# A change to a kernel

A Trainium2 kernel in raw Bass. Each change is traced through the code before it is run; then its result is given, and at the end why.

## The inputs

The reference program's inputs, by name, type and shape:

~~~text
x: float32 [32, 128, 2048]
cond_128: float32 [32, 128]
fside_S_0: float32 [128]
L0_cond_weight: float32 [128, 32, 9]
L0_cond_c_weight: float32 [128, 128]
L1_cond_W0: float32 [128, 128]
L1_cond_b0: float32 [128]
L1_cond_W1: float32 [128, 128]
L1_cond_b1: float32 [128]
L1_cond_W2: float32 [128, 8]
L1_cond_b2: float32 [8]
L1_cond_weight: float32 [8, 128, 128, 1]
L1_cond_bias_k: float32 [8, 128]
L2_cond_W0: float32 [128, 128]
L2_cond_b0: float32 [128]
L2_cond_W1: float32 [128, 128]
L2_cond_b1: float32 [128]
L2_cond_W2: float32 [128, 8]
L2_cond_b2: float32 [8]
L2_cond_weight: float32 [8, 128, 128, 1]
L2_cond_bias_k: float32 [8, 128]
L3_cond_weight: float32 [128, 32, 9]
L3_cond_c_weight: float32 [128, 128]
~~~

## The kernel

This version passes the check below. Parts that the changes do not touch are left out, as marked.

~~~python
from contextlib import ExitStack
import concourse.bass as bass
from concourse import mybir
F32 = mybir.dt.float32
F32R = mybir.dt.float32r
ALU = mybir.AluOpType
ACT = mybir.ActivationFunctionType
AX = mybir.AxisListType
N, C, L = 32, 128, 2048
G = 4
GC = C // G
TAPS, PAD = 9, 4
PH = C // GC
S = L // PH
JB = 3
SLOTS = PH * JB + PH - 1
FIRST = PH - 1
K = 8
D = 128
DMA = 16
RELAY = G * DMA
ATT = 2 * K
BIAS = 2 * G + 1
def conditioned_residual_kernel(nc, x, cond, side, conv0_w, ctx0_w, mix1, mix2, conv3_w, ctx3_w, out):
    ctx = ExitStack()
    with ctx:
        def sb(name, shape, dt=F32):
            return ctx.enter_context(nc.sbuf_tensor(name, shape, dt))
        def sem(name):
            return ctx.enter_context(nc.semaphore(name))
        x_in = [sb(f"x_in{i}", [C, L]) for i in range(2)]
        x_phase = sb("x_phase", [C, PH, S])
        x_tap = sb("x_tap", [C, G, S])
        x_hi = [sb(f"x_hi{i}", [C, G, S + 2], F32R) for i in range(2)]
        x_lo = [sb(f"x_lo{i}", [C, G, S + 2], F32R) for i in range(2)]
# ... lines 36 to 48 left out
        mix1_w = sb("mix1_w", [C, K, C])
# ... lines 50 to 56 left out
        att_tab = sb("att_tab", [C, N, ATT])
# ... lines 58 to 61 left out
        ident = sb("ident", [C, C])
        ones = sb("ones", [GC, C])
# ... lines 64 to 67 left out
        conv3_in = o0[:, 1248:1248 + GC * TAPS].rearrange("o (c k) -> o c k", k=TAPS)
        side_rep = [o0[0:1, 1536:2048], z_phase[0:1, 3, :]]
# ... lines 70 to 72 left out
        ctx_in = [z3[:, 128 * l:128 * l + 128] for l in range(2)]
        condT = z3[:, 256:256 + N]
        cond_in = z3[0:N, 288:416]
        ctx_rep = [o1[:, 512 * l:512 * l + 512] for l in range(2)]
        side_in = sb("side_in", [1, C])[:, :]
        mlp_w = [[o1[:, 1024 + 256 * l + 128 * m:1152 + 256 * l + 128 * m] for m in range(2)] for l in range(2)]
        mlp_b = [[o1[:, 1536 + 2 * l + m:1537 + 2 * l + m] for m in range(2)] for l in range(2)]
        key_w = [o1[:, 1544 + K * l:1544 + K * l + K] for l in range(2)]
        key_b = [o1[0:1, 1560 + K * l:1560 + K * l + K] for l in range(2)]
        bias_k = [o1[0:K, 1576 + 128 * l:1704 + 128 * l] for l in range(2)]
# ... lines 83 to 87 left out
        att = [soft[:, 16 + K * l:16 + K * l + K] for l in range(2)]
# ... lines 89 to 92 left out
        spread = sb("spread", [N, N, 2 * K])
        mix2_in = y_phase[:, :, :].rearrange("c p s -> c (p s)")[:, 0:K * C].rearrange("o (k i) -> o k i", i=C)
        ps = ctx.enter_context(nc.psum_tensor("ps", [C, 8, 512], F32))
        conv_w_in = [sem(f"conv_w_in{l}") for l in range(2)]
        ctx_w_in = [sem(f"ctx_w_in{l}") for l in range(2)]
        cond_arrived = sem("cond_arrived")
        side_arrived = sem("side_arrived")
        mlp_w_arrived = sem("mlp_w_arrived")
        mlp_arrived = sem("mlp_arrived")
        mix1_arrived = sem("mix1_arrived")
        mix2_arrived = sem("mix2_arrived")
        ident_step = sem("ident_step")
# ... lines 105 to 108 left out
        taps_lo_done = [sem(f"taps_lo_done{l}") for l in range(2)]
        condT_psum = sem("condT_psum")
        condT_done = sem("condT_done")
        ctxT_psum = [sem(f"ctxT_psum{l}") for l in range(2)]
        ctx_rep_done = [sem(f"ctx_rep_done{l}") for l in range(2)]
        bias_psum = [sem(f"bias_psum{l}") for l in range(2)]
        bias_tab_done = sem("bias_tab_done")
        hidden_psum = sem("hidden_psum")
        hidden_done = sem("hidden_done")
# ... lines 118 to 120 left out
        att_step = sem("att_step")
        spread_done = sem("spread_done")
        attT_psum = sem("attT_psum")
        attT_done = sem("attT_done")
        att_tab_psum = sem("att_tab_psum")
        att_tab_done = sem("att_tab_done")
# ... lines 127 to 130 left out
        mix2T_psum = sem("mix2T_psum")
        mix2T_done = sem("mix2T_done")
        halo_done = sem("halo_done")
        x_loaded = [sem(f"x_loaded{i}") for i in range(2)]
        x_phased = sem("x_phased")
        x_relaid = sem("x_relaid")
        x_split = sem("x_split")
        conv0_done = sem("conv0_done")
        y_evac = sem("y_evac")
# ... lines 140 to 154 left out
        def wait(eng, s, value):
            if not isinstance(value, int) or value > 0:
                eng.wait_ge(s, value)
# ... lines 158 to 160 left out
            def has(self, d):
                return not isinstance(self.half, int) or 0 <= self.i + d < N
            def at(self, i):
                return isinstance(self.half, int) and self.i == i
            def par(self, d):
                return (self.parity + d) % 2
            def pair(self, d):
                return self.half + (self.parity + d) // 2
        LOOP = (2, (N - 4) // 2)
        def steps(eng, one):
            for i in range(2 * LOOP[0]):
                one(Step(i // 2, i % 2) if i else first)
            with eng.Fori(LOOP[0], LOOP[1]) as half:
                one(Step(half, 0))
                one(Step(half, 1))
            for i in range(2 * LOOP[1], N + 2):
                one(Step(i // 2, i % 2))
        first = Step(0, 0)
        def window_bank(l, j):
            return (j, (4, 5, 7)[j])[l]
# ... lines 181 to 183 left out
        def _(sp):
            def count(value):
                return value if isinstance(value, int) else sp.snap(sp.to_reg(value))
            def load_x(t, d):
                b, read = count(t.i + d), count(t.i + d - 1)
                src = x[b]
                wait(sp, x_phased, read)
                sp.dma_start(x_in[t.par(d)][:, :], src).then_inc(x_loaded[t.par(d)], DMA)
            def relay_x(t, d):
                b = t.i + d
                written, read = count(b + 1), 0 if t is first and d == 0 else count(x_splits(b - 1))
                wait(sp, x_split, read)
                wait(sp, x_phased, written)
                for g in range(G):
                    sp.dma_start(x_tap[:, g, :], x_phase[GC * g:GC * g + GC, :, :]).then_inc(x_relaid, DMA)
            def relay_y(t):
                read, written = count(2 * t.i), [count(G * t.i + g + 1) for g in range(G)]
                wait(sp, y_split, read)
                for g in range(G):
                    wait(sp, y_evac, written[g])
                    sp.dma_start(y_phase[GC * g:GC * g + GC, :, :], y_tap[:, g, :]).then_inc(y_relaid, DMA)
            def relay_z(t):
                written, read = count(2 * t.i), count(2 * (t.i - 1))
                wait(sp, z_evac, written)
                wait(sp, z_split, read)
                for g in range(G):
                    sp.dma_start(z_tap[:, g, :], z_phase[GC * g:GC * g + GC, :, :]).then_inc(z_relaid, DMA)
            def store(t):
                b, written = count(t.i - 3), count(G * PH * (t.i - 2))
                dst = out[b]
                wait(sp, out_evac, written)
                sp.dma_start(dst, out_sb[t.par(-3)][:, :]).then_inc(out_stored[t.par(-3)], DMA)
            def one(t):
                if t.has(1):
                    relay_x(t, 1)
                if t.has(3):
                    load_x(t, 3)
                if t.has(-3):
                    store(t)
                if t.has(0):
                    relay_y(t)
                if t.has(-1):
                    relay_z(t)
            sp.dma_start(conv0_in, conv0_w).then_inc(conv_w_in[0], DMA)
            load_x(first, 0)
            load_x(first, 1)
            relay_x(first, 0)
            load_x(first, 2)
            sp.dma_start(mix1_w[:, :, :], mix1[6].rearrange("k o i -> o k i")).then_inc(mix1_arrived, DMA)
            sp.wait_ge(mix2T_psum, 2)
            steps(sp, one)
            b = N - 1
            for g in range(G):
                sp.wait_ge(out_evac, G * PH * b + PH * (g + 1))
                sp.dma_start(out[b, GC * g:GC * g + GC, :], out_sb[b % 2][GC * g:GC * g + GC, :])\
                  .then_inc(out_stored[b % 2], DMA)
            sp.wait_ge(out_stored[0], DMA * (N // 2))
            sp.wait_ge(out_stored[1], DMA * (N // 2 - 1 + G))
        def pad_taps(eng, l, src, dst):
            eng.memset(dst, 0.0).then_inc(padded_step[l], 1)
            eng.wait_ge(conv_w_in[l], DMA)
            eng.wait_ge(padded_step[l], 1)
            eng.tensor_copy(dst[:, :, FIRST:FIRST + TAPS], src).then_inc(padded_step[l], 1)
            eng.wait_ge(ident_step, 2)
            eng.wait_ge(padded_step[l], 2)
            for g in range(G):
                r = slice(GC * g, GC * g + GC)
                eng.tensor_tensor(out=dst[r, :, FIRST + PAD], in0=dst[r, :, FIRST + PAD],
                                  in1=ident[r, GC * g:GC * g + GC], op=ALU.add).then_inc(padded_step[l], 1)
        def cut_windows(eng, l, src):
            eng.wait_ge(padded_step[l], 2 + G)
            for j in range(JB):
                for q in range(PH):
                    a = PH * (j - 1) - q + PAD + FIRST
                    eng.tensor_copy(windows[l][:, j, q, :].rearrange("o (c p) -> o c p", p=PH), src[:, :, a:a + PH])\
                       .then_inc(windows_cut[l], 1)
        @block.gpsimd
        def _(pool):
            pool.memset(ident[:, :], 0.0).then_inc(ident_step, 1)
            pool.wait_ge(ident_step, 1)
            pool.affine_select(out=ident[:, :], in_=ident[:, :], compare_op=ALU.not_equal, fill=1.0, base=0,
                               pattern=[[-1, C]], channel_multiplier=1).then_inc(ident_step, 1)
            pool.memset(ones[:, :], 1.0).then_inc(ident_step, 1)
            pool.memset(bias_tab[:, :, :], 0.0).then_inc(ident_step, 1)
            for l, m in enumerate((mix1, mix2)):
                pool.dma_start(mlp_b[l][0], m[1].rearrange("(c a) -> c a", a=1)).then_inc(mlp_arrived, DMA)
                pool.dma_start(mlp_b[l][1], m[3].rearrange("(c a) -> c a", a=1)).then_inc(mlp_arrived, DMA)
                pool.dma_start(key_w[l], m[4]).then_inc(mlp_arrived, DMA)
                pool.dma_start(key_b[l], m[5].rearrange("(a k) -> a k", a=1)).then_inc(mlp_arrived, DMA)
                pool.dma_start(bias_k[l], m[7]).then_inc(mlp_arrived, DMA)
            for buf in x_hi + x_lo + z_hi + z_lo:
                pool.memset(buf[:, :, 0:S + 2:S + 1].bitcast(F32), 0.0).then_inc(halo_done, 1)
            pad_taps(pool, 1, conv3_in, padded3)
            cut_windows(pool, 1, padded3)
        HALOS = 8
        @block.scalar
        def _(act):
            def phase_x(t, d):
                b = t.i + d
                act.wait_ge(x_loaded[t.par(d)], DMA * (t.pair(d) + 1))
                wait(act, x_relaid, RELAY * b)
                act.activation(x_phase[:, :, :], x_in[t.par(d)][:, :].rearrange("c (s p) -> c p s", p=PH),
                               ACT.Copy).then_inc(x_phased, 1)
            def copy_bias(t):
                wait(act, y_evac, G * (t.i - 1))
                wait(act, z_evac, 2 * (t.i - 2))
                wait(act, out_evac, G * PH * (t.i - 3))
                act.activation(bias_cur[t.par(0)][:, :], bias_tab[:, t.i, :], ACT.Copy).then_inc(bias_done, 1)
            def evac_y(t, g):
                b = t.i
                if g == 0:
                    act.wait_ge(bias_done, b + 1)
                    wait(act, y_relaid, RELAY * b)
                act.wait_ge(conv0_done, G * b + g + 1)
                act.activation(y_tap[:, g, :], ps[:, g, :], ACT.Identity,
                               bias=bias_cur[t.par(0)][:, g:g + 1]).then_inc(y_evac, 1)
            def evac_z(t):
                b = t.i - 1
# ... lines 302 to 308 left out
            def evac_out(t):
                b = t.i - 2
                act.wait_ge(bias_done, t.i + 1)
                wait(act, out_stored[t.par(0)], DMA * t.pair(-2))
                o = out_sb[t.par(0)][:, :].rearrange("c (s p) -> c p s", p=PH)
                for g in range(G):
                    act.wait_ge(conv3_done, G * b + g + 1)
                    for q in range(PH):
                        act.activation(o[GC * g:GC * g + GC, q, :], ps[GC * q:GC * q + GC, 2 + g, :], ACT.Identity,
                                       bias=bias_cur[t.par(0)][GC * q:GC * q + GC, G + g:G + g + 1])\
                           .then_inc(out_evac, 1)
            def taps_high(l, j):
                hi, view = ((taps0_hi, "r g (o q) -> r g q o"), (taps3_hi, "r g (q o) -> r g q o"))[l]
                act.wait_ge(windows_done[l], j + 1)
                act.activation(hi[:, j, :, :].rearrange(view, q=PH),
                               ps[:, window_bank(l, j), :].rearrange("r (q g o) -> r g q o", q=PH, g=G), ACT.Copy)\
                   .then_inc(taps_hi_done[l], 1)
            def gelus(m):
                act.wait_ge(hidden_psum, m + 1)
                for l in range(2):
                    act.activation(hid[l][m], ps[:, 6, 64 + 32 * (2 * m + l):96 + 32 * (2 * m + l)], ACT.Gelu,
                                   bias=mlp_b[l][m]).then_inc(hidden_done, 1)
            def one(t):
                if t is not first:
                    copy_bias(t)
                    for g in range(G):
                        if t.has(0):
                            evac_y(t, g)
                        if g == 1 and t.has(2):
                            phase_x(t, 2)
                        if g < JB and t.at(1):
                            taps_high(1, g)
                if t.has(-1):
                    evac_z(t)
                if t.has(-2):
                    evac_out(t)
            act.dma_start(cond_in, cond).then_inc(cond_arrived, DMA)
            act.dma_start(ctx_in[0], ctx0_w).then_inc(ctx_w_in[0], DMA)
            act.dma_start(side_in, side.rearrange("(a c) -> a c", a=1)).then_inc(side_arrived, DMA)
            act.dma_start(mlp_w[0][0], mix1[0]).then_inc(mlp_w_arrived, DMA)
            act.dma_start(mlp_w[1][0], mix2[0]).then_inc(mlp_w_arrived, DMA)
            phase_x(first, 0)
            act.dma_start(ctx_in[1], ctx3_w).then_inc(ctx_w_in[1], DMA)
            act.dma_start(mlp_w[0][1], mix1[2]).then_inc(mlp_w_arrived, DMA)
            act.dma_start(mlp_w[1][1], mix2[2]).then_inc(mlp_w_arrived, DMA)
            act.dma_start(mix2_in, mix2[6].rearrange("k o i -> o k i")).then_inc(mix2_arrived, DMA)
            act.dma_start(conv3_in, conv3_w).then_inc(conv_w_in[1], DMA)
            for j in range(JB):
                taps_high(0, j)
            gelus(0)
            phase_x(first, 1)
            gelus(1)
            act.wait_ge(bias_tab_done, 2)
            copy_bias(first)
            evac_y(first, 0)
            act.wait_ge(max_done, 2)
            for l in range(2):
                act.activation(att_exp[l], ps[0:N, 6, 192 + K * l:192 + K * l + K], ACT.Exp,
                               bias=att_max[l], accum_out=att_sum[l]).then_inc(exp_done, 1)
            evac_y(first, 1)
            evac_y(first, 2)
            for h in range(2):
                act.wait_ge(mix2T_psum, h + 1)
                act.activation(mix2_wT[:, 4 * h:4 * h + 4, :].rearrange("i k o -> i (k o)"), ps[:, 4 + h, :],
                               ACT.Copy).then_inc(mix2T_done, 1)
            evac_y(first, 3)
            phase_x(first, 2)
            act.wait_ge(bias_tab_done, 3)
            steps(act, one)
        @block.vector
        def _(dve):
            def split(done, before, hi, lo, src):
                dve.tensor_copy(hi, src).then_inc(done, 1)
                dve.wait_ge(done, before + 1)
                dve.tensor_tensor(out=lo, in0=src, in1=hi.bitcast(F32), op=ALU.subtract).then_inc(done, 1)
            def split_x(t, d):
                b, p = t.i + d, t.par(d)
                dve.wait_ge(x_relaid, RELAY * (b + 1))
                wait(dve, conv0_done, G * (b - 1))
                split(x_split, x_splits(b - 1), x_hi[p][:, :, 1:S + 1], x_lo[p][:, :, 1:S + 1], x_tap[:, :, :])
            def split_y(t):
                b = t.i
                dve.wait_ge(y_relaid, RELAY * (b + 1))
                wait(dve, mix_done, PH * b)
                split(y_split, 2 * b, y_hi[:, :, :], y_lo[:, :, :], y_phase[:, :, :])
            def split_z(t):
                b, p = t.i - 2, t.par(-2)
                dve.wait_ge(z_relaid, RELAY * (b + 1))
                wait(dve, conv3_done, G * (b - 1))
                split(z_split, 2 * b, z_hi[p][:, :, 1:S + 1], z_lo[p][:, :, 1:S + 1], z_tap[:, :, :])
            def mix_matrices(t):
                b, cur = t.i, att_cur[t.par(0)]
                dve.tensor_copy(cur[:, :], att_tab[:, b, :]).then_inc(cur_done, 1)
                dve.wait_ge(cur_done, b + 1)
                wait(dve, prod_done, b)
                for k in range(K):
                    for l, (w, mat, acc) in enumerate(((mix1_w, mat1, acc1), (mix2_wT, mat2T, acc2))):
                        src, dst = (acc, mat) if k % 2 else (mat, acc)
                        if k:
                            dve.wait_ge(mats_step, 2 * K * b + 2 * (k - 1) + l + 1)
                        dve.scalar_tensor_tensor(out=dst[:, :], in0=w[:, k, :], scalar=cur[:, K * l + k:K * l + k + 1],
                                                 in1=(src if k else ident)[:, :], op0=ALU.mult, op1=ALU.add)\
                           .then_inc(mats_step, 1)
            def split_product(t):
                b = t.i - 1
                dve.wait_ge(prod_done, b + 1)
                wait(dve, mix_done, PH * b)
                split(prod_split, 2 * b, prod_hi[:, :], prod_lo[:, :], ps[:, 6, 0:C])
            def one(t):
                if t.has(-1) and not t.has(0):
                    split_product(t)
                if t.has(-2) and not t.at(N + 1):
                    split_z(t)
                if t.has(1):
                    split_x(t, 1)
                if t.has(-1) and t.has(0):
                    split_product(t)
                if t.at(1):
                    taps_low(1)
                if t.has(0):
                    mix_matrices(t)
                    split_y(t)
            def taps_low(l):
                hi, lo, view = ((taps0_hi, taps0_lo, "r g (o q) -> r g q o"),
                                (taps3_hi, taps3_lo, "r g (q o) -> r g q o"))[l]
                for j in range(JB):
                    dve.wait_ge(taps_hi_done[l], j + 1)
                    dve.tensor_tensor(out=lo[:, j, :, :].rearrange(view, q=PH),
                                      in0=ps[:, window_bank(l, j), :].rearrange("r (q g o) -> r g q o", q=PH, g=G),
                                      in1=hi[:, j, :, :].rearrange(view, q=PH).bitcast(F32), op=ALU.subtract)\
                       .then_inc(taps_lo_done[l], 1)
            def bias_columns(l):
                view = "d (g o q) -> d g q o" if l == 0 else "d (g q o) -> d g q o"
                rep = ctx_rep[l].rearrange(view, g=G, q=PH)
                srep = side_rep[l].rearrange(view, g=G, q=PH)
                dve.wait_ge(ctxT_psum[l], 1)
                dve.wait_ge(side_arrived, DMA)
                for q in range(PH):
                    dve.tensor_copy(rep[:, :, q, :], ps[:, 7, 128 * l:128 * l + 128].rearrange("d (g o) -> d g o", g=G))\
                       .then_inc(ctx_rep_done[l], 1)
                    dve.tensor_copy(srep[:, :, q, :], side_in.rearrange("d (g o) -> d g o", g=G))\
                       .then_inc(ctx_rep_done[l], 1)
            def bias_table(l):
                dve.wait_ge(bias_psum[l], 1)
                dve.wait_ge(ident_step, 4)
                dve.tensor_copy(bias_tab[:, 2 * l:2 * l + N, G * l:G * l + G],
                                ps[:, 7, 256 + 128 * l:384 + 128 * l].rearrange("c (g n) -> c n g", g=G))\
                   .then_inc(bias_tab_done, 1)
            pad_taps(dve, 0, conv0_in, padded0)
            cut_windows(dve, 0, padded0)
            dve.wait_ge(condT_psum, 1)
            dve.tensor_copy(condT, ps[:, 6, 0:N]).then_inc(condT_done, 1)
            dve.wait_ge(halo_done, HALOS)
            taps_low(0)
            for g in range(G):
                dve.wait_ge(x_relaid, RELAY)
                split(x_split, 2 * g, x_hi[0][:, g, 1:S + 1], x_lo[0][:, g, 1:S + 1], x_tap[:, g, :])
            bias_columns(0)
            bias_table(0)
            dve.wait_ge(logits_psum, 1)
            for l in range(2):
                dve.tensor_reduce(out=att_max[l], in_=ps[0:N, 6, 192 + K * l:192 + K * l + K], axis=AX.X, op=ALU.max,
                                  negate=True).then_inc(max_done, 1)
            bias_columns(1)
            bias_table(1)
            for l in range(2):
                dve.wait_ge(exp_done, l + 1)
                dve.reciprocal(att_inv[l], att_sum[l]).then_inc(att_step, 1)
                dve.wait_ge(att_step, 2 * l + 1)
                dve.tensor_scalar(att[l], att_exp[l], att_inv[l], None, ALU.mult).then_inc(att_step, 1)
            dve.wait_ge(att_step, 4)
            dve.tensor_tensor(out=spread[:, :, :],
                              in0=soft[:, 16:32].rearrange("n (a k) -> n a k", a=1).to_broadcast([N, N, 2 * K]),
                              in1=ident[0:N, 0:N].rearrange("n (m a) -> n m a", a=1).to_broadcast([N, N, 2 * K]),
                              op=ALU.mult).then_inc(spread_done, 1)
            dve.wait_ge(attT_psum, 1)
            dve.tensor_copy(attT_sb[:, :, :], ps[0:K, 6, 256:320].rearrange("k (l n) -> k l n", l=2))\
               .then_inc(attT_done, 1)
            split_x(first, 1)
            dve.wait_ge(att_tab_psum, 1)
            dve.tensor_copy(att_tab[:, :, :], ps[:, 0, :].rearrange("c (n k) -> c n k", n=N)).then_inc(att_tab_done, 1)
            dve.wait_ge(agg_psum, 1)
            dve.tensor_copy(agg[:, :, :], ps[:, 6, 320:384].rearrange("c (l n) -> c l n", l=2)).then_inc(agg_done, 1)
            dve.wait_ge(mixed_psum, 1)
            dve.wait_ge(att_tab_done, 1)
            dve.tensor_tensor(out=mixed_terms, in0=ps[:, 7, 0:N * K].rearrange("c (k n) -> c n k", k=K),
                              in1=att_tab[:, :, K:2 * K], op=ALU.mult).then_inc(mixed_step, 1)
            dve.wait_ge(mixed_step, 1)
            dve.tensor_reduce(out=mixed_sum, in_=mixed_terms, axis=AX.X, op=ALU.add).then_inc(mixed_step, 1)
            dve.wait_ge(agg_done, 1)
            for l in range(2):
                dve.wait_ge(mixed_step, 2 + l)
                dve.tensor_tensor(out=mixed_sum if l == 0 else bias_tab[:, 1:N + 1, 2 * G], in0=mixed_sum,
                                  in1=agg[:, l, :], op=ALU.add).then_inc(mixed_step if l == 0 else bias_tab_done, 1)
            dve.wait_ge(mix1_arrived, DMA)
            dve.wait_ge(mix2T_done, 2)
            mix_matrices(first)
            split_y(first)
            steps(dve, lambda t: None if t is first else one(t))
            b = N - 1
            for g in range(G):
                dve.wait_ge(z_relaid, RELAY * (b + 1))
                if g == 0:
                    dve.wait_ge(conv3_done, G * (b - 1))
                split(z_split, 2 * (b + g), z_hi[b % 2][:, g, 1:S + 1], z_lo[b % 2][:, g, 1:S + 1], z_tap[:, g, :])
        @block.tensor
        def _(pe):
# ... lines 516 to 523 left out
            def conv0_tile(t, g):
                b = t.i
                if t is first:
                    pe.wait_ge(x_split, 2 * (g + 1))
                elif g == 0:
                    pe.wait_ge(x_split, x_splits(b))
                    wait(pe, z_evac, 2 * (b - 1))
                if g == 2:
                    wait(pe, out_evac, G * PH * (b - 3) + 2 * PH)
                if t.at(1) or t.at(2) and g >= 2:
                    pe.wait_ge(y_evac, G * (b - 1) + g + 1)
                conv_tile(g, g, x_hi[t.par(0)], x_lo[t.par(0)], taps0_hi, taps0_lo, conv0_done)
            def mix(t):
                b = t.i - 1
                pe.wait_ge(y_split, 2 * b + 2)
                pe.wait_ge(prod_split, 2 * b + 2)
                for q in range(PH):
                    bank = (4, 5, 0, 1)[q]
                    if q == 0:
                        wait(pe, out_evac, G * PH * (b - 1))
                    if q == 2 and t.has(0):
                        pe.wait_ge(y_evac, G * t.i + 2)
                    for n, (w, a) in enumerate(((prod_hi, y_hi), (prod_hi, y_lo), (prod_lo, y_hi))):
                        last = pe.matmul(ps[:, bank, :], w[:, :], a[:, q, :], start=(n == 0), stop=(n == 2))
                    last.then_inc(mix_done, 1)
            def product(t):
                b = t.i - 1
                pe.wait_ge(mats_step, 2 * K * (b + 1))
                wait(pe, prod_split, 2 * b)
                pe.matmul(ps[:, 6, 0:C], mat1[:, :], mat2T[:, :], start=True, stop=True).then_inc(prod_done, 1)
            def conv3(t):
                b = t.i - 2
                if not t.at(N + 1):
                    pe.wait_ge(z_split, 2 * b + 2)
                for g in range(G):
                    if t.at(N + 1):
                        pe.wait_ge(z_split, 2 * (b + g + 1))
                    if g == 0 and t.has(0):
                        pe.wait_ge(y_evac, G * t.i + 4)
                    if g == 0 and not t.has(0):
                        wait(pe, out_evac, G * PH * b)
                    if g == 2 and t.has(-1):
                        pe.wait_ge(z_evac, 2 * (b + 1) + 1)
                    conv_tile(g, 2 + g, z_hi[t.par(0)], z_lo[t.par(0)], taps3_hi, taps3_lo, conv3_done)
            def one(t):
                for g in range(G):
                    if t.has(0) and t is not first:
                        conv0_tile(t, g)
                        if t.at(1) and g < JB:
                            tap_windows(1, g)
                    if g == 1 and t.has(-1):
                        product(t)
                if t.at(1):
                    pe.wait_ge(taps_lo_done[1], JB)
                if t.has(-1):
                    mix(t)
                if t.has(-2):
                    conv3(t)
            def tap_windows(l, j):
                pe.wait_ge(windows_cut[l], PH * (j + 1))
                if l == 1 and j == 0:
                    pe.wait_ge(mix2T_done, 2)
                if l == 1 and j == 2:
                    pe.wait_ge(bias_tab_done, 3)
                for q in range(PH):
                    last = pe.transpose(ps[:, window_bank(l, j), 128 * q:128 * q + 128], windows[l][:, j, q, :],
                                        ident[:, :])
                last.then_inc(windows_done[l], 1)
            def conv_bias(l):
                pe.wait_ge(ctx_rep_done[l], 2 * PH)
                for g in range(G):
                    o = ps[:, 7, 256 + 128 * l + N * g:256 + 128 * l + N * g + N]
                    pe.matmul(o, ctx_rep[l][:, 128 * g:128 * g + 128], condT, start=True, stop=False)
                    last = pe.matmul(o, side_rep[l][:, 128 * g:128 * g + 128], ones[0:1, 0:N], start=False, stop=True)
                last.then_inc(bias_psum[l], 1)
            def hidden(m):
                if m == 0:
                    pe.wait_ge(mlp_w_arrived, 4 * DMA)
                    pe.wait_ge(mlp_arrived, 10 * DMA)
                else:
                    pe.wait_ge(hidden_done, 2)
                for l in range(2):
                    at = 64 + 32 * (2 * m + l)
                    last = pe.matmul(ps[:, 6, at:at + 32], mlp_w[l][m], condT if m == 0 else hid[l][0],
                                     start=True, stop=True)
                last.then_inc(hidden_psum, 1)
            def logits():
                pe.wait_ge(hidden_done, 4)
                for l in range(2):
                    o = ps[0:N, 6, 192 + K * l:192 + K * l + K]
                    pe.matmul(o, hid[l][1], key_w[l], start=True, stop=False)
                    last = pe.matmul(o, ones[0:1, 0:N], key_b[l], start=False, stop=True)
                last.then_inc(logits_psum, 1)
            pe.wait_ge(ident_step, 3)
            pe.wait_ge(cond_arrived, DMA)
            pe.transpose(ps[:, 6, 0:N], cond_in, ident[0:N, 0:N]).then_inc(condT_psum, 1)
            pe.wait_ge(ctx_w_in[0], DMA)
            pe.transpose(ps[:, 7, 0:128], ctx_in[0], ident[:, :]).then_inc(ctxT_psum[0], 1)
            for j in range(JB):
                tap_windows(0, j)
            pe.wait_ge(condT_done, 1)
            hidden(0)
            pe.wait_ge(taps_lo_done[0], JB)
            conv0_tile(first, 0)
            hidden(1)
            conv_bias(0)
            conv0_tile(first, 1)
            logits()
            pe.wait_ge(ctx_w_in[1], DMA)
            pe.wait_ge(bias_tab_done, 1)
            pe.transpose(ps[:, 7, 128:256], ctx_in[1], ident[:, :]).then_inc(ctxT_psum[1], 1)
            pe.wait_ge(mix2_arrived, DMA)
            for h in range(2):
                for k in range(4):
                    last = pe.transpose(ps[:, 4 + h, 128 * k:128 * k + 128], mix2_in[:, 4 * h + k, :], ident[:, :])
                last.then_inc(mix2T_psum, 1)
            conv0_tile(first, 2)
            conv_bias(1)
            pe.wait_ge(att_step, 4)
            for l in range(2):
                last = pe.transpose(ps[0:K, 6, 256 + N * l:256 + N * l + N], att[l], ident[0:N, 0:N])
            last.then_inc(attT_psum, 1)
            pe.wait_ge(spread_done, 1)
            pe.wait_ge(y_evac, 1)
            pe.matmul(ps[:, 0, :], ones[0:N, :], spread[:, :, :].rearrange("n m k -> n (m k)"), start=True, stop=True)\
              .then_inc(att_tab_psum, 1)
            conv0_tile(first, 3)
            pe.wait_ge(attT_done, 1)
            for l in range(2):
                last = pe.matmul(ps[:, 6, 320 + N * l:320 + N * l + N], bias_k[l], attT_sb[:, l, :], start=True, stop=True)
            last.then_inc(agg_psum, 1)
            pe.wait_ge(agg_done, 1)
            pe.wait_ge(mix2T_done, 2)
            pe.wait_ge(bias_tab_done, 2)
            for k in range(K):
                last = pe.matmul(ps[:, 7, N * k:N * k + N], mix2_wT[:, k, :], agg[:, 0, :], start=True, stop=True)
            last.then_inc(mixed_psum, 1)
            pe.wait_ge(att_tab_done, 1)
            steps(pe, one)
_INS = ['x', 'cond_128', 'fside_S_0', 'L0_cond_weight', 'L0_cond_c_weight',
        'L1_cond_W0', 'L1_cond_b0', 'L1_cond_W1', 'L1_cond_b1', 'L1_cond_W2', 'L1_cond_b2', 'L1_cond_weight',
        'L1_cond_bias_k', 'L2_cond_W0', 'L2_cond_b0', 'L2_cond_W1', 'L2_cond_b1', 'L2_cond_W2', 'L2_cond_b2',
        'L2_cond_weight', 'L2_cond_bias_k', 'L3_cond_weight', 'L3_cond_c_weight']
def kernel(**inputs):
# ... lines 668 to 673 left out
    for name in _INS:
# ... lines 675 to 678 left out
        a[name] = nc.dram_tensor(f"in_{name}", v.shape, _mybir.dt.from_np(v.dtype), kind="ExternalInput").ap()
    out = nc.dram_tensor("out", (N, C, L), F32, kind="ExternalOutput").ap()
# ... lines 681 to 686 left out
~~~

## The check

Each version is built for the chip and then run in the instruction-level simulator with its race detector on. The run must end, and the outputs must be finite and agree with the reference within bounds. A version can fail by a data race, a semaphore race, a deadlock, NaN or inf, wrong values, a read of memory that it has not written, or a refusal by the build. The simulator fills memory that was never written with NaN and refuses most reads of bytes that still belong to an earlier tile. The race detector takes semaphore waits and drains, with what follows from them, as order. Queue order serves between TensorE's matmuls and transposes, except in the row-tile case below; on another engine it does not order a compute instruction's write after an earlier compute instruction's read, whatever the distance. It also counts as data races, when nothing orders them, two engines on one PSUM bank and 32-partition quadrant, reads included; two matmuls from different row tiles of one tiling mode into one bank and quadrant; and two Pool instructions in which different Q7 cores both read or both write the same 16 partitions, the cores being counted from each operand's start partition. A wait on an engine's compute instruction covers its earlier compute instructions. Most reads of SBUF or PSUM bytes last written under another tensor's name are refused, padding included.

## Change 1, to the kernel above

~~~diff
--- before.py
+++ after.py
@@ -97,8 +97,10 @@
         ctx_w_in = [sem(f"ctx_w_in{l}") for l in range(2)]
         cond_arrived = sem("cond_arrived")
         side_arrived = sem("side_arrived")
-        mlp_w_arrived = sem("mlp_w_arrived")
-        mlp_arrived = sem("mlp_arrived")
+        hidden_w_in = [sem(f"hidden_w_in{m}") for m in range(2)]
+        hidden_b_in = sem("hidden_b_in")
+        key_arrived = sem("key_arrived")
+        bias_k_in = sem("bias_k_in")
         mix1_arrived = sem("mix1_arrived")
         mix2_arrived = sem("mix2_arrived")
         ident_step = sem("ident_step")
@@ -131,6 +133,7 @@
         mix2T_psum = sem("mix2T_psum")
         mix2T_done = sem("mix2T_done")
         halo_done = sem("halo_done")
+        x0_halves = [sem(f"x0_half{h}") for h in range(2)]
         x_loaded = [sem(f"x_loaded{i}") for i in range(2)]
         x_phased = sem("x_phased")
         x_relaid = sem("x_relaid")
@@ -225,11 +228,14 @@
                 if t.has(-1):
                     relay_z(t)
             sp.dma_start(conv0_in, conv0_w).then_inc(conv_w_in[0], DMA)
-            load_x(first, 0)
+            for h in range(2):
+                sp.dma_start(x_in[0][:, h * L // 2:(h + 1) * L // 2], x[0, :, h * L // 2:(h + 1) * L // 2])\
+                  .then_inc(x0_halves[h], DMA)
+            relay_x(first, 0)
             load_x(first, 1)
-            relay_x(first, 0)
+            sp.dma_start(mix2_in, mix2[6].rearrange("k o i -> o k i")).then_inc(mix2_arrived, DMA)
+            sp.dma_start(mix1_w[:, :, :], mix1[6].rearrange("k o i -> o k i")).then_inc(mix1_arrived, DMA)
             load_x(first, 2)
-            sp.dma_start(mix1_w[:, :, :], mix1[6].rearrange("k o i -> o k i")).then_inc(mix1_arrived, DMA)
             sp.wait_ge(mix2T_psum, 2)
             steps(sp, one)
             b = N - 1
@@ -266,13 +272,15 @@
             pool.memset(ones[:, :], 1.0).then_inc(ident_step, 1)
             pool.memset(bias_tab[:, :, :], 0.0).then_inc(ident_step, 1)
             for l, m in enumerate((mix1, mix2)):
-                pool.dma_start(mlp_b[l][0], m[1].rearrange("(c a) -> c a", a=1)).then_inc(mlp_arrived, DMA)
-                pool.dma_start(mlp_b[l][1], m[3].rearrange("(c a) -> c a", a=1)).then_inc(mlp_arrived, DMA)
-                pool.dma_start(key_w[l], m[4]).then_inc(mlp_arrived, DMA)
-                pool.dma_start(key_b[l], m[5].rearrange("(a k) -> a k", a=1)).then_inc(mlp_arrived, DMA)
-                pool.dma_start(bias_k[l], m[7]).then_inc(mlp_arrived, DMA)
+                pool.dma_start(mlp_b[l][0], m[1].rearrange("(c a) -> c a", a=1)).then_inc(hidden_b_in, DMA)
+                pool.dma_start(mlp_b[l][1], m[3].rearrange("(c a) -> c a", a=1)).then_inc(hidden_b_in, DMA)
+            for l, m in enumerate((mix1, mix2)):
+                pool.dma_start(key_w[l], m[4]).then_inc(key_arrived, DMA)
+                pool.dma_start(key_b[l], m[5].rearrange("(a k) -> a k", a=1)).then_inc(key_arrived, DMA)
             for buf in x_hi + x_lo + z_hi + z_lo:
                 pool.memset(buf[:, :, 0:S + 2:S + 1].bitcast(F32), 0.0).then_inc(halo_done, 1)
+            for l, m in enumerate((mix1, mix2)):
+                pool.dma_start(bias_k[l], m[7]).then_inc(bias_k_in, DMA)
             pad_taps(pool, 1, conv3_in, padded3)
             cut_windows(pool, 1, padded3)
         HALOS = 8
@@ -280,7 +288,7 @@
         def _(act):
             def phase_x(t, d):
                 b = t.i + d
-                act.wait_ge(x_loaded[t.par(d)], DMA * (t.pair(d) + 1))
+                act.wait_ge(x_loaded[t.par(d)], DMA * (t.pair(d) + t.par(d)))
                 wait(act, x_relaid, RELAY * b)
                 act.activation(x_phase[:, :, :], x_in[t.par(d)][:, :].rearrange("c (s p) -> c p s", p=PH),
                                ACT.Copy).then_inc(x_phased, 1)
@@ -325,11 +333,14 @@
                    .then_inc(taps_hi_done[l], 1)
             def gelus(m):
                 act.wait_ge(hidden_psum, m + 1)
+                act.wait_ge(hidden_b_in, 4 * DMA)
                 for l in range(2):
                     act.activation(hid[l][m], ps[:, 6, 64 + 32 * (2 * m + l):96 + 32 * (2 * m + l)], ACT.Gelu,
                                    bias=mlp_b[l][m]).then_inc(hidden_done, 1)
             def one(t):
                 if t is not first:
+                    if t.at(1):
+                        act.wait_ge(bias_tab_done, 3)
                     copy_bias(t)
                     for g in range(G):
                         if t.has(0):
@@ -343,28 +354,26 @@
                 if t.has(-2):
                     evac_out(t)
             act.dma_start(cond_in, cond).then_inc(cond_arrived, DMA)
+            act.dma_start(mlp_w[0][0], mix1[0]).then_inc(hidden_w_in[0], DMA)
+            act.dma_start(mlp_w[1][0], mix2[0]).then_inc(hidden_w_in[0], DMA)
+            act.dma_start(mlp_w[0][1], mix1[2]).then_inc(hidden_w_in[1], DMA)
+            act.dma_start(mlp_w[1][1], mix2[2]).then_inc(hidden_w_in[1], DMA)
             act.dma_start(ctx_in[0], ctx0_w).then_inc(ctx_w_in[0], DMA)
             act.dma_start(side_in, side.rearrange("(a c) -> a c", a=1)).then_inc(side_arrived, DMA)
-            act.dma_start(mlp_w[0][0], mix1[0]).then_inc(mlp_w_arrived, DMA)
-            act.dma_start(mlp_w[1][0], mix2[0]).then_inc(mlp_w_arrived, DMA)
-            phase_x(first, 0)
-            act.dma_start(ctx_in[1], ctx3_w).then_inc(ctx_w_in[1], DMA)
-            act.dma_start(mlp_w[0][1], mix1[2]).then_inc(mlp_w_arrived, DMA)
-            act.dma_start(mlp_w[1][1], mix2[2]).then_inc(mlp_w_arrived, DMA)
-            act.dma_start(mix2_in, mix2[6].rearrange("k o i -> o k i")).then_inc(mix2_arrived, DMA)
-            act.dma_start(conv3_in, conv3_w).then_inc(conv_w_in[1], DMA)
             for j in range(JB):
                 taps_high(0, j)
+            act.dma_start(ctx_in[1], ctx3_w).then_inc(ctx_w_in[1], DMA)
+            act.dma_start(conv3_in, conv3_w).then_inc(conv_w_in[1], DMA)
             gelus(0)
-            phase_x(first, 1)
             gelus(1)
-            act.wait_ge(bias_tab_done, 2)
-            copy_bias(first)
-            evac_y(first, 0)
             act.wait_ge(max_done, 2)
             for l in range(2):
                 act.activation(att_exp[l], ps[0:N, 6, 192 + K * l:192 + K * l + K], ACT.Exp,
                                bias=att_max[l], accum_out=att_sum[l]).then_inc(exp_done, 1)
+            act.wait_ge(bias_tab_done, 1)
+            copy_bias(first)
+            evac_y(first, 0)
+            phase_x(first, 1)
             evac_y(first, 1)
             evac_y(first, 2)
             for h in range(2):
@@ -373,7 +382,6 @@
                                ACT.Copy).then_inc(mix2T_done, 1)
             evac_y(first, 3)
             phase_x(first, 2)
-            act.wait_ge(bias_tab_done, 3)
             steps(act, one)
         @block.vector
         def _(dve):
@@ -409,25 +417,26 @@
                         dve.scalar_tensor_tensor(out=dst[:, :], in0=w[:, k, :], scalar=cur[:, K * l + k:K * l + k + 1],
                                                  in1=(src if k else ident)[:, :], op0=ALU.mult, op1=ALU.add)\
                            .then_inc(mats_step, 1)
-            def split_product(t):
-                b = t.i - 1
+            def split_product(t, d):
+                b = t.i + d
                 dve.wait_ge(prod_done, b + 1)
                 wait(dve, mix_done, PH * b)
                 split(prod_split, 2 * b, prod_hi[:, :], prod_lo[:, :], ps[:, 6, 0:C])
             def one(t):
-                if t.has(-1) and not t.has(0):
-                    split_product(t)
                 if t.has(-2) and not t.at(N + 1):
                     split_z(t)
+                if t.at(1):
+                    split_product(t, -1)
+                    taps_low(1)
                 if t.has(1):
                     split_x(t, 1)
-                if t.has(-1) and t.has(0):
-                    split_product(t)
-                if t.at(1):
-                    taps_low(1)
+                if t.has(-1) and t.has(0) and not t.at(1):
+                    split_product(t, -1)
                 if t.has(0):
                     mix_matrices(t)
                     split_y(t)
+                if t.at(N - 1):
+                    split_product(t, 0)
             def taps_low(l):
                 hi, lo, view = ((taps0_hi, taps0_lo, "r g (o q) -> r g q o"),
                                 (taps3_hi, taps3_lo, "r g (q o) -> r g q o"))[l]
@@ -458,19 +467,24 @@
             cut_windows(dve, 0, padded0)
             dve.wait_ge(condT_psum, 1)
             dve.tensor_copy(condT, ps[:, 6, 0:N]).then_inc(condT_done, 1)
-            dve.wait_ge(halo_done, HALOS)
+            for h in range(2):
+                dve.wait_ge(x0_halves[h], DMA)
+                half = dve.tensor_copy(x_phase[:, :, h * S // 2:(h + 1) * S // 2],
+                                       x_in[0][:, h * L // 2:(h + 1) * L // 2].rearrange("c (s p) -> c p s", p=PH))
+            half.then_inc(x_phased, 1)
             taps_low(0)
-            for g in range(G):
-                dve.wait_ge(x_relaid, RELAY)
-                split(x_split, 2 * g, x_hi[0][:, g, 1:S + 1], x_lo[0][:, g, 1:S + 1], x_tap[:, g, :])
-            bias_columns(0)
-            bias_table(0)
             dve.wait_ge(logits_psum, 1)
             for l in range(2):
                 dve.tensor_reduce(out=att_max[l], in_=ps[0:N, 6, 192 + K * l:192 + K * l + K], axis=AX.X, op=ALU.max,
                                   negate=True).then_inc(max_done, 1)
-            bias_columns(1)
-            bias_table(1)
+            dve.wait_ge(halo_done, HALOS)
+            for g in range(G):
+                dve.wait_ge(x_relaid, RELAY)
+                split(x_split, 2 * g, x_hi[0][:, g, 1:S + 1], x_lo[0][:, g, 1:S + 1], x_tap[:, g, :])
+                if g == 0:
+                    bias_columns(0)
+                if g == 1:
+                    bias_table(0)
             for l in range(2):
                 dve.wait_ge(exp_done, l + 1)
                 dve.reciprocal(att_inv[l], att_sum[l]).then_inc(att_step, 1)
@@ -481,14 +495,18 @@
                               in0=soft[:, 16:32].rearrange("n (a k) -> n a k", a=1).to_broadcast([N, N, 2 * K]),
                               in1=ident[0:N, 0:N].rearrange("n (m a) -> n m a", a=1).to_broadcast([N, N, 2 * K]),
                               op=ALU.mult).then_inc(spread_done, 1)
+            bias_columns(1)
+            bias_table(1)
             dve.wait_ge(attT_psum, 1)
             dve.tensor_copy(attT_sb[:, :, :], ps[0:K, 6, 256:320].rearrange("k (l n) -> k l n", l=2))\
                .then_inc(attT_done, 1)
-            split_x(first, 1)
             dve.wait_ge(att_tab_psum, 1)
-            dve.tensor_copy(att_tab[:, :, :], ps[:, 0, :].rearrange("c (n k) -> c n k", n=N)).then_inc(att_tab_done, 1)
+            dve.tensor_copy(att_tab[:, :, :], ps[:, 3, :].rearrange("c (n k) -> c n k", n=N)).then_inc(att_tab_done, 1)
             dve.wait_ge(agg_psum, 1)
             dve.tensor_copy(agg[:, :, :], ps[:, 6, 320:384].rearrange("c (l n) -> c l n", l=2)).then_inc(agg_done, 1)
+            dve.wait_ge(mix1_arrived, DMA)
+            dve.wait_ge(mix2T_done, 2)
+            split_x(first, 1)
             dve.wait_ge(mixed_psum, 1)
             dve.wait_ge(att_tab_done, 1)
             dve.tensor_tensor(out=mixed_terms, in0=ps[:, 7, 0:N * K].rearrange("c (k n) -> c n k", k=K),
@@ -500,8 +518,6 @@
                 dve.wait_ge(mixed_step, 2 + l)
                 dve.tensor_tensor(out=mixed_sum if l == 0 else bias_tab[:, 1:N + 1, 2 * G], in0=mixed_sum,
                                   in1=agg[:, l, :], op=ALU.add).then_inc(mixed_step if l == 0 else bias_tab_done, 1)
-            dve.wait_ge(mix1_arrived, DMA)
-            dve.wait_ge(mix2T_done, 2)
             mix_matrices(first)
             split_y(first)
             steps(dve, lambda t: None if t is first else one(t))
@@ -546,8 +562,8 @@
                     for n, (w, a) in enumerate(((prod_hi, y_hi), (prod_hi, y_lo), (prod_lo, y_hi))):
                         last = pe.matmul(ps[:, bank, :], w[:, :], a[:, q, :], start=(n == 0), stop=(n == 2))
                     last.then_inc(mix_done, 1)
-            def product(t):
-                b = t.i - 1
+            def product(t, d):
+                b = t.i + d
                 pe.wait_ge(mats_step, 2 * K * (b + 1))
                 wait(pe, prod_split, 2 * b)
                 pe.matmul(ps[:, 6, 0:C], mat1[:, :], mat2T[:, :], start=True, stop=True).then_inc(prod_done, 1)
@@ -571,12 +587,14 @@
                         conv0_tile(t, g)
                         if t.at(1) and g < JB:
                             tap_windows(1, g)
-                    if g == 1 and t.has(-1):
-                        product(t)
+                    if g == 1 and t.has(-1) and t.has(0):
+                        product(t, -1)
                 if t.at(1):
                     pe.wait_ge(taps_lo_done[1], JB)
                 if t.has(-1):
                     mix(t)
+                if t.at(N - 1):
+                    product(t, 0)
                 if t.has(-2):
                     conv3(t)
             def tap_windows(l, j):
@@ -597,9 +615,9 @@
                     last = pe.matmul(o, side_rep[l][:, 128 * g:128 * g + 128], ones[0:1, 0:N], start=False, stop=True)
                 last.then_inc(bias_psum[l], 1)
             def hidden(m):
+                pe.wait_ge(hidden_w_in[m], 2 * DMA)
                 if m == 0:
-                    pe.wait_ge(mlp_w_arrived, 4 * DMA)
-                    pe.wait_ge(mlp_arrived, 10 * DMA)
+                    pe.wait_ge(condT_done, 1)
                 else:
                     pe.wait_ge(hidden_done, 2)
                 for l in range(2):
@@ -609,6 +627,7 @@
                 last.then_inc(hidden_psum, 1)
             def logits():
                 pe.wait_ge(hidden_done, 4)
+                pe.wait_ge(key_arrived, 4 * DMA)
                 for l in range(2):
                     o = ps[0:N, 6, 192 + K * l:192 + K * l + K]
                     pe.matmul(o, hid[l][1], key_w[l], start=True, stop=False)
@@ -617,48 +636,45 @@
             pe.wait_ge(ident_step, 3)
             pe.wait_ge(cond_arrived, DMA)
             pe.transpose(ps[:, 6, 0:N], cond_in, ident[0:N, 0:N]).then_inc(condT_psum, 1)
-            pe.wait_ge(ctx_w_in[0], DMA)
-            pe.transpose(ps[:, 7, 0:128], ctx_in[0], ident[:, :]).then_inc(ctxT_psum[0], 1)
             for j in range(JB):
                 tap_windows(0, j)
-            pe.wait_ge(condT_done, 1)
             hidden(0)
+            hidden(1)
+            logits()
+            for l in range(2):
+                pe.wait_ge(ctx_w_in[l], DMA)
+                pe.transpose(ps[:, 7, 128 * l:128 * l + 128], ctx_in[l], ident[:, :]).then_inc(ctxT_psum[l], 1)
             pe.wait_ge(taps_lo_done[0], JB)
             conv0_tile(first, 0)
-            hidden(1)
             conv_bias(0)
+            pe.wait_ge(att_step, 4)
+            for l in range(2):
+                last = pe.transpose(ps[0:K, 6, 256 + N * l:256 + N * l + N], att[l], ident[0:N, 0:N])
+            last.then_inc(attT_psum, 1)
             conv0_tile(first, 1)
-            logits()
-            pe.wait_ge(ctx_w_in[1], DMA)
-            pe.wait_ge(bias_tab_done, 1)
-            pe.transpose(ps[:, 7, 128:256], ctx_in[1], ident[:, :]).then_inc(ctxT_psum[1], 1)
+            conv_bias(1)
+            pe.wait_ge(spread_done, 1)
+            pe.matmul(ps[:, 3, :], ones[0:N, :], spread[:, :, :].rearrange("n m k -> n (m k)"), start=True, stop=True)\
+              .then_inc(att_tab_psum, 1)
             pe.wait_ge(mix2_arrived, DMA)
             for h in range(2):
                 for k in range(4):
                     last = pe.transpose(ps[:, 4 + h, 128 * k:128 * k + 128], mix2_in[:, 4 * h + k, :], ident[:, :])
                 last.then_inc(mix2T_psum, 1)
             conv0_tile(first, 2)
-            conv_bias(1)
-            pe.wait_ge(att_step, 4)
-            for l in range(2):
-                last = pe.transpose(ps[0:K, 6, 256 + N * l:256 + N * l + N], att[l], ident[0:N, 0:N])
-            last.then_inc(attT_psum, 1)
-            pe.wait_ge(spread_done, 1)
-            pe.wait_ge(y_evac, 1)
-            pe.matmul(ps[:, 0, :], ones[0:N, :], spread[:, :, :].rearrange("n m k -> n (m k)"), start=True, stop=True)\
-              .then_inc(att_tab_psum, 1)
-            conv0_tile(first, 3)
             pe.wait_ge(attT_done, 1)
+            pe.wait_ge(bias_k_in, 2 * DMA)
             for l in range(2):
                 last = pe.matmul(ps[:, 6, 320 + N * l:320 + N * l + N], bias_k[l], attT_sb[:, l, :], start=True, stop=True)
             last.then_inc(agg_psum, 1)
+            pe.wait_ge(att_tab_done, 1)
+            conv0_tile(first, 3)
             pe.wait_ge(agg_done, 1)
             pe.wait_ge(mix2T_done, 2)
             pe.wait_ge(bias_tab_done, 2)
             for k in range(K):
                 last = pe.matmul(ps[:, 7, N * k:N * k + N], mix2_wT[:, k, :], agg[:, 0, :], start=True, stop=True)
             last.then_inc(mixed_psum, 1)
-            pe.wait_ge(att_tab_done, 1)
             steps(pe, one)
 _INS = ['x', 'cond_128', 'fside_S_0', 'L0_cond_weight', 'L0_cond_c_weight',
         'L1_cond_W0', 'L1_cond_b0', 'L1_cond_W1', 'L1_cond_b1', 'L1_cond_W2', 'L1_cond_b2', 'L1_cond_weight',
~~~

### Trace

1. The diff, hunk by hunk.
- Semaphores: `mlp_w_arrived` and `mlp_arrived` become `hidden_w_in[0..1]`, `hidden_b_in`, `key_arrived`, `bias_k_in`; `x0_halves` is new.
- SP: x[0] arrives in two halves; `mix2_in` moves here from ACT; order of `relay_x`, `load_x`, `mix1_w` changes.
- Pool: biases, keys and `bias_k` get separate semaphores; `bias_k` follows the halos.
- `phase_x`: the `x_loaded` count loses one for parity 0.
- ACT: `gelus` waits for `hidden_b_in`; `copy_bias` waits change; prologue reordered.
- DVE: writes x_phase for step 0; logits max, `bias_columns`, `bias_table`, `split_x`, `split_product` move.
- PE: `product(t, d)`, with one at t = N-1; prologue reordered; ctx transposes paired in bank 7; attention table moves from bank 0 to bank 3.

2. The x_loaded counts. Sample 0 no longer increments `x_loaded[0]`, so sample 2 brings it to 16. `DMA * (t.pair(d) + t.par(d))` gives: b=1, pair 0, par 1: 16; b=2, pair 1, par 0: 16; b=3, pair 1, par 1: 32; b=30, pair 15, par 0: 240; b=31, 256. Parity 0 has 15 loads (b=2..30), 240 in all; parity 1 has 16, 256 in all. The counts agree.

3. x_phase for step 0. DVE waits `x0_halves[h]` ≥ 16 and copies source columns 0:1024 and 1024:2048 as [128, 4, 256] into x_phase columns 0:256 and 256:512. Both shapes agree, and both operands are fp32 SBUF. Only the second copy increments `x_phased`, which covers the first. Could ACT's increment meet the wait for 1? ACT's `phase_x(first, 1)` waits `x_relaid` ≥ 64, and the four relays are issued after `wait(sp, x_phased, written)` with 1. It cannot. The reload of x_in[0] for b=2 waits `x_phased` ≥ 1, so the read precedes it.

4. Small-weight counts. `hidden_w_in[m]` gets two DMAs, 32, and `hidden` waits `2 * DMA`. `hidden_b_in` gets four, 64; `key_arrived` four, 64; `bias_k_in` two, 32. Each wait is for the full sum, so no partial completion satisfies it. `hidden(0)` now carries `condT_done`, and bank 6 is then free of DVE's condT read.

5. Bank 6 in the new order. `hidden(1)` waits `hidden_done` ≥ 2, `logits` ≥ 4, so ACT's GELU reads are over before each PE write. DVE's max waits `logits_psum`; ACT's Exp waits `max_done` ≥ 2; the `att` transposes wait `att_step` ≥ 4, which follows both Exps. No two engines are unordered there.

6. Bank 7, with the ctx transposes. PE now runs
`pe.wait_ge(ctx_w_in[l], DMA)` and `pe.transpose(ps[:, 7, 128 * l:128 * l + 128], ctx_in[l], ident[:, :]).then_inc(ctxT_psum[l], 1)` for l = 0, then 1. The old second transpose stood behind `pe.wait_ge(bias_tab_done, 1)`; that wait is gone from this place.
DVE's `bias_columns(0)` has `dve.wait_ge(ctxT_psum[0], 1)` and `dve.wait_ge(side_arrived, DMA)`, then four copies reading `ps[:, 7, 0:128]`.
Question: does anything put the l = 1 transpose (columns 128:256, bank 7, all four quadrants) before or after those reads?

7. Testing it from PE's side. Before the l = 1 transpose PE has waited on `ident_step`, `cond_arrived`, `windows_cut[0]`, `hidden_w_in`, `condT_done`, `hidden_done`, `key_arrived`, `ctx_w_in[0]`, `ctx_w_in[1]`. The last is a DMA issued by ACT after `taps_high(0, j)`. None follows from `bias_columns(0)`. The DVE increments among them (`windows_cut[0]`, `condT_done`) precede it by far. So the transpose is not after the reads.

8. Testing it from DVE's side. Before `bias_columns(0)` DVE has waited on its own steps, `condT_psum`, `x0_halves`, `taps_hi_done[0]`, `logits_psum`, `halo_done`, `x_relaid` ≥ 64, `x_split`, `ctxT_psum[0]`, `side_arrived`. The latest PE instruction among these is the l = 0 transpose. `x_relaid` comes from SP, whose relay follows only DVE's `x_phased`. `ctxT_psum[1]` is waited on only in `bias_columns(1)`, after the spread. So the transpose is not before the reads either.
The columns differ, but the Trainium skill's PSUM page states that a collision is decided by bank and quadrant, not by address, and that the hardware does not arbitrate it. The check counts it in the same way. This pair is unordered. If ctx_in[1] lands late, the write can truly overlap the copies.

9. The other bank 7 uses. `conv_bias(0)` waits `ctx_rep_done[0]` ≥ 8, after the reads; `bias_table(0)` waits `bias_psum[0]`; `conv_bias(1)` waits `ctx_rep_done[1]` ≥ 8, and DVE reaches `bias_columns(1)` only after `bias_table(0)`. `mixed` waits `bias_tab_done` ≥ 2. These close, leaving the one pair.

10. Would the run stop earlier by a deadlock? PE up to logits needs DVE's windows, condT and ACT's `taps_high(0, *)` and GELUs. DVE's wait for `logits_psum` precedes the x splits, and PE's path to logits needs no x split. `conv0_tile(first, 0)` needs `x_split` ≥ 2, given at g = 0. `conv_bias(0)` needs the columns, also at g = 0; `bias_table(0)` at g = 1 needs `bias_psum[0]`, which PE gives before waiting on `att_step`. ACT's Exps come before `evac_y(first, 0)`. No cycle shows here.

11. Bank 3 for the attention table. The matmul writes it before `conv0_tile(first, 3)`, which waits `att_tab_done` ≥ 1, set by DVE's read of bank 3. Ordered.

12. `copy_bias(first)` after `bias_tab_done` ≥ 1 reads row 0 only; `bias_table(1)` writes rows 2:34 and the mixed sum rows 1:33. No overlap. Step t = 1 waits for 3.

13. The product at the end. At t = 31 PE runs `product(t, -1)` for b = 30 and then `product(t, 0)` for b = 31, behind `mats_step` ≥ 512 and `prod_split` ≥ 62. DVE's `split_product(t, 0)` follows `mix_matrices` and waits `mix_done` ≥ 124, which `mix` at t = 31 gives before the product. At t = 32 no second product runs, since `t.has(0)` is false. The counts fit.

14. Aliases through o0, o1, z3 and z_phase rest partly on left-out lines, and nothing is concluded from them. `mix2_in` in y_phase is finished before `relay_y`, because SP waits `mix2T_psum` ≥ 2 first.

15. Weighing. Counts, the x path, banks 3 and 6 and the tail hold. The fault met is the l = 1 ctx transpose into bank 7 beside DVE's reads of the l = 0 columns: no semaphore orders them on any schedule. The forecast is a data race on PSUM bank 7.

Verdict before the run: it fails with a data race (chance of passing: 5 in 100).

### Result

The version failed with a data race.

~~~text
PsumBankConflict: PSUM bank conflict (core 0): DVE READ(ps) and the earlier PE WRITE(ps) both use PSUM bank 7, partitions 0-31, and nothing orders them: the earlier instruction is PE instruction #23 and engine DVE is only synchronized with PE instructions through #22.
Prior Instruction I-1894 :  PE Matmult wait:S[ctx_w_in1]>=16 out=[dt.float32@ps_set+3712:[[4096, 128], [1, 128]]] in=[dt.float32@ident_set:[[128, 128], [1, 128]], dt.float32@z_tap_set+1664:[[2048, 128], [1, 128]]] start_tensor_calc=True stop_tensor_calc=True is_transpose=True tile_size=(128, 128) tile_position=(0, 0)  update:S[ctxT_psum1]++1
Current Instruction I-1119 : DVE TensorCopy wait:S[side_arrived]>=16 out=[dt.float32@out_sb1_set:[[2048, 128], [4, 128]]] in=[dt.float32@ps_set+3584:[[4096, 128], [1, 128]]]  update:S[ctx_rep_done0]++1
~~~

## Trying a fix

Steps 6 to 8 found this pair: PE #23 is the l = 1 transpose to ps offset 3712, the DVE copy reads offset 3584, both bank 7. DVE's order ends at #22, `ctxT_psum[0]`; waiting on `ctxT_psum[1]` covers both and keeps the transposes paired.

~~~diff
--- before.py
+++ after.py
@@ -451,5 +451,5 @@
                 rep = ctx_rep[l].rearrange(view, g=G, q=PH)
                 srep = side_rep[l].rearrange(view, g=G, q=PH)
-                dve.wait_ge(ctxT_psum[l], 1)
+                dve.wait_ge(ctxT_psum[1], 1)
                 dve.wait_ge(side_arrived, DMA)
                 for q in range(PH):
~~~

Both transposes now precede the copies, since the second increment also covers the earlier PE instruction. No new cycle appears: before `ctxT_psum[1]` PE needs the logits path and `ctx_w_in[1]`, neither of which waits for `bias_columns(0)` or an x split. The later bank 7 writes already wait for `ctx_rep_done` or `bias_tab_done`. The remaining risk is a second fault hidden by the first, likely through a buffer alias on left-out lines. Chance of passing: 83 in 100.

The patched version passed the check.

The pass confirms the cause and that no second fault showed in the check; the patched version was not run on a chip. The patch cures the race with one changed wait. It gives up the copies of l = 0 beside the second transpose: they now need `ctx_w_in[1]` too. `ctxT_psum[0]` is left without a waiter. The forecast's alias risk was a guess at left-out lines, and no such fault appeared.

## Why change 1 failed

The rule is that of the Trainium skill's PSUM page, which step 8 cites: what counts is the bank and quadrant. A wait for the first of two writes therefore does not protect a read from the second. In the passing kernel the l = 1 transpose stood on PE behind `conv_bias(0)`, whose `pe.wait_ge(ctx_rep_done[l], 2 * PH)` waits for all the copies of `bias_columns(0)`, and behind `pe.wait_ge(bias_tab_done, 1)`, which `bias_table(0)` meets after those copies on DVE. Either wait put the write after the reads, and the change moved the transpose ahead of the first and dropped the second. On a chip an overlap would raise `PSUM_COLLISION` and can give wrong data.

The trace in hindsight. The forecast was right, and steps 6 to 8 decided it. The list of DVE's waits in step 8 leaves out `conv_w_in[0]` and `ident_step`, both in `pad_taps`; neither follows from the l = 1 transpose, so the conclusion of the step stands.

Step 9 holds where it says the other bank 7 uses "close, leaving the one pair": the patched version orders that pair alone and passes. The four copies of `bias_columns(0)` from bank 7 all stand against the second transpose, so they are one pair of code lines.

Step 14 left the aliases through left-out lines open. The check of the patched version met no fault there.

To carry over. When a change moves an engine's PSUM access ahead of a wait, check every other engine's access to that bank and quadrant, reads included and even at disjoint columns, for waits or drains that still order the two.
